# A change to a kernel

A Trainium2 kernel in Tile for eight cores. Each change is traced through the code before it is run; then its result is given, and at the end why.

## The inputs

From the reference program:

~~~python
kernel_name = 'mk_sandwich_d2_jaxref_r8_40702d'
~~~

The reference program's inputs, by name, type and shape, before any split over the cores:

~~~text
L0_attn_hidden_states: bfloat16 [2, 512, 256]
L0_attn_Wq: bfloat16 [256, 2048]
L0_attn_Wk: bfloat16 [256, 2048]
L0_attn_Wv: bfloat16 [256, 2048]
L0_attn_Wo: bfloat16 [2048, 256]
L0_attn_bo: bfloat16 [256]
L0_ffn_router_w: bfloat16 [256, 8]
L0_ffn_gate_w: bfloat16 [8, 256, 256]
L0_ffn_up_w: bfloat16 [8, 256, 256]
L0_ffn_down_w: bfloat16 [8, 256, 256]
L0_ffn_shared_gate_w: bfloat16 [256, 256]
L0_ffn_shared_up_w: bfloat16 [256, 256]
L0_ffn_shared_down_w: bfloat16 [256, 256]
L1_attn_Wqkv: bfloat16 [256, 384]
L1_attn_bqkv: bfloat16 [384]
L1_attn_Wo: bfloat16 [256, 256]
L1_attn_bo: bfloat16 [256]
L1_ffn_router_w: bfloat16 [256, 8]
L1_ffn_gate_w: bfloat16 [8, 256, 256]
L1_ffn_up_w: bfloat16 [8, 256, 256]
L1_ffn_down_w: bfloat16 [8, 256, 256]
L1_ffn_shared_gate_w: bfloat16 [256, 256]
L1_ffn_shared_up_w: bfloat16 [256, 256]
L1_ffn_shared_down_w: bfloat16 [256, 256]
~~~

## The kernel

This version passes the check below.

~~~python
from concourse import mybir
import concourse.bass as bass
from contextlib import ExitStack
F32 = mybir.dt.float32
BF = mybir.dt.bfloat16
FH = mybir.dt.float16
ALU = mybir.AluOpType
ACT = mybir.ActivationFunctionType
ET = mybir.EngineType
G = [list(range(8))]
EPS = 1e-5
KVS = 1.0 / 16.0
def input_shard_spec():
    hs = ("core_b", "hbm")
    return {
        "L0_attn_hidden_states": ("core_a", None, None),
        "L0_attn_Wk": (None, hs),
        "L0_attn_Wv": (None, hs),
    }
def kernel(tc, ins, outs):
    with tc.manual_schedule(engines={ET.PE, ET.Activation, ET.DVE, ET.Pool}):
        body(tc, ins, outs)
def body(tc, ins, outs):
    nc = tc.nc
    V, S, T, P, SY = nc.vector, nc.scalar, nc.tensor, nc.gpsimd, nc.sync
    with ExitStack() as ctx:
        cst = ctx.enter_context(tc.sbuf_pool(name="cst", bufs=1))
        hp_ = ctx.enter_context(tc.sbuf_pool(name="hp", bufs=3))
        def ct(name, shape, dt=FH):
            return cst.tile(shape, dt, name=name)
        pool = {}
        def pt_(name="pa"):
            return pool["p"].tile([128, 512], F32, name=name, tag="r", bufs=pool["n"])
        def keep(name):
            return pool["p"].tile([128, 512], F32, name=name, tag="k" + name, bufs=1)
        x = ins["L0_attn_hidden_states"]
        xb = ct("xb", [128, 4, 256], BF)
        xr = x[0].rearrange("(t p) d -> p t d", p=128)
        SY.dma_start(out=xb[:, 0:2], in_=xr[:, 0:2])
        wkv = ct("wkv", [128, 2, 1024], BF)
        S.dma_start(out=xb[:, 2:4], in_=xr[:, 2:4])
        SY.dma_start(out=wkv[:, :, 0:512], in_=ins["L0_attn_Wk"].rearrange("(k p) n -> p k n", p=128))
        S.dma_start(out=wkv[:, :, 512:1024], in_=ins["L0_attn_Wv"].rearrange("(k p) n -> p k n", p=128))
        wq = ct("wq", [128, 2, 2048], BF)
        SY.dma_start(out=wq[:], in_=ins["L0_attn_Wq"].rearrange("(k p) n -> p k n", p=128))
        wo = ct("wo", [128, 16, 256], BF)
        rwb = ct("rwb", [128, 4, 8], BF)
        for i, L in enumerate(("L0", "L1")):
            SY.dma_start(out=rwb[:, 2 * i:2 * i + 2], in_=ins[L + "_ffn_router_w"].rearrange("(k p) n -> p k n", p=128))
        wqkv = ct("wqkv", [128, 2, 384], BF)
        SY.dma_start(out=wqkv[:], in_=ins["L1_attn_Wqkv"].rearrange("(k p) n -> p k n", p=128))
        SY.dma_start(out=wo[:], in_=ins["L0_attn_Wo"].rearrange("(k p) n -> p k n", p=128))
        brow = ct("brow", [128, 896], BF)
        def load_ffn(L):
            w = {}
            gu = ct(L + "gu", [128, 9, 2, 2, 256], BF)
            dn = ct(L + "dn", [128, 9, 2, 256], BF)
            SY.dma_start(out=gu[:, 8, 0], in_=ins[L + "_ffn_shared_gate_w"].rearrange("(k p) n -> p k n", p=128))
            SY.dma_start(out=gu[:, 8, 1], in_=ins[L + "_ffn_shared_up_w"].rearrange("(k p) n -> p k n", p=128))
            SY.dma_start(out=dn[:, 8], in_=ins[L + "_ffn_shared_down_w"].rearrange("(k p) n -> p k n", p=128))
            for e in range(8):
                for q, nm in ((0, "gate"), (1, "up")):
                    SY.dma_start(out=gu[:, e, q], in_=ins[L + "_ffn_%s_w" % nm][e].rearrange("(k p) n -> p k n", p=128))
                SY.dma_start(out=dn[:, e], in_=ins[L + "_ffn_down_w"][e].rearrange("(k p) n -> p k n", p=128))
            w["gu"], w["dn"] = gu, dn
            return w
        zer = ct("zer", [128, 512], BF)
        V.memset(zer[:], 0.0)
        identf = ct("identf", [128, 128], F32)
        P.memset(identf[:], 0.0)
        P.affine_select(out=identf[:], in_=identf[:], compare_op=ALU.not_equal, fill=1.0, base=0,
                        pattern=[[-1, 128]], channel_multiplier=1)
        junk = ct("junk", [128, 8], F32)
        S.activation(out=junk[:], in_=zer[:, 0:8], func=ACT.Silu)
        mhalf = ct("mhalf", [128, 8], F32)
        V.memset(mhalf[:], -0.5)
        phalf = ct("phalf", [128, 1], F32)
        V.memset(phalf[:], 0.5)
        stt = ct("stt", [128, 13, 2, 6], F32)
        V.memset(stt[:, :, 1, :], 0.0)
        V.memset(stt[:, :, 1, 2:3], 256 * EPS)
        va = ct("va", [128, 4, 4, 2, 65])
        V.memset(va[:, :, :, :, 64:65], 1.0)
        pid_v = V.partition_id()
        ident = ct("ident", [128, 128])
        nident = ct("nident", [128, 128])
        V.tensor_scalar(out=nident[:], in0=identf[:], scalar1=-1.0, scalar2=None, op0=ALU.mult)
        V.tensor_copy(ident[:], identf[:])
        hident = ct("hident", [128, 128])
        P.memset(brow[:], 0.0)
        iota8 = ct("iota8", [128, 8], F32)
        P.iota(iota8[:], pattern=[[1, 8]], base=0, channel_multiplier=0, allow_small_or_imprecise_dtypes=True)
        stA = ExitStack()
        pool["p"] = stA.enter_context(tc.psum_pool(name="psA", bufs=1))
        pool["n"] = 5
        pool["w"] = "w"
        def warm(n, dep=None, cols=512):
            w = pool["p"].tile([128, 512], F32, name="warm", tag=pool["w"], bufs=pool["n"] if pool["w"] == "r" else 1)
            for i in range(n):
                T.matmul(out=w[0:128 if dep is None else dep.shape[1], 0:cols], lhsT=zer[:, 0:128] if dep is None else dep,
                         rhs=zer[:, 0:cols], start=True, stop=True)
        warm(8)
        si = [0]
        def ln_stats(src, nm, pw=True):
            i = si[0]
            si[0] += 1
            V.bn_stats(out=stt[:, i, 0, :], in_=src)
            mv = ct(nm + "mv", [128, 2], F32)
            V.bn_aggr(out=mv[:], in_=stt[:, i])
            rs = ct(nm + "rs", [128, 1], F32)
            P.tensor_tensor(out=rs[:], in0=mv[:, 1:2], in1=mhalf[:, 0:1], op=ALU.pow)
            return mv, rs
        def transp(dst, src_tiles, eng, nm, dt=FH, idn=None):
            pt = pt_("pt" + nm)
            pv = pt[:].bitcast(dt) if dt != F32 else pt[:]
            n = len(src_tiles)
            for i, s_ in enumerate(src_tiles):
                T.transpose(out=pv[:, i * 128:(i + 1) * 128], in_=s_, identity=(idn or ident)[:])
            if eng is S:
                S.copy(out=dst, in_=pv[:, 0:n * 128])
            else:
                V.tensor_copy(dst, pv[:, 0:n * 128])
        own = pid_v % 4
        b4 = (pid_v // 4) * 4
        mvA = ct("mvA", [128, 4, 2], F32)
        rsA = ct("rsA", [128, 4], F32)
        xn = ct("xn", [128, 4, 256])
        xT = ct("xT", [128, 4, 2, 128])
        def bn(t):
            V.bn_stats(out=stt[:, t, 0, :], in_=xb[:, t])
        def agg(t):
            V.bn_aggr(out=mvA[:, t], in_=stt[:, t])
            if t == 0:
                V.tensor_scalar(out=xn[:, t], in0=xb[:, t], scalar1=mvA[:, t, 0:1], scalar2=None, op0=ALU.subtract)
            else:
                S.activation(out=xn[:, t], in_=xb[:, t], func=ACT.Identity, scale=-1.0, bias=mvA[:, t, 0:1])
            if t % 2:
                P.tensor_tensor(out=rsA[:, t - 1:t + 1], in0=mvA[:, t - 1:t + 1, 1], in1=mhalf[:, 0:2], op=ALU.pow)
        si[0] = 4
        bn(0)
        agg(0)
        bn(1)
        bn(2)
        agg(1)
        bn(3)
        agg(2)
        agg(3)
        ka = ct("ka", [128, 4, 512])
        pkk = [keep("pkk0"), keep("pkk1")]
        pool["n"] = 5
        def trA(t):
            pt = pt_("ptA")
            for k in range(2):
                T.matmul(out=pt[:, k * 128:k * 128 + 128], lhsT=xn[:, t, k * 128:k * 128 + 128], rhs=(nident if t else ident)[:], start=True, stop=True)
            dst = xT[:, t].rearrange("p k n -> p (k n)")
            if t in (1, 2):
                V.tensor_copy(dst, pt[:, 0:256])
            else:
                S.copy(out=dst, in_=pt[:, 0:256])
        def kvproj(t):
            pk = pt_("pk")
            pvs = [pt_("pv")] if t < 3 else [pt_("pv"), pt_("pv")]
            n = 512 // len(pvs)
            for dk in range(2):
                T.matmul(out=pk[:], lhsT=xT[:, t, dk], rhs=wkv[:, dk, 0:512], start=dk == 0, stop=dk == 1)
            for i, p in enumerate(pvs):
                for dk in range(2):
                    T.matmul(out=p[:, 0:n], lhsT=xT[:, t, dk], rhs=wkv[:, dk, 512 + i * n:512 + (i + 1) * n], start=dk == 0, stop=dk == 1)
            S.activation(out=ka[:, t], in_=pk[:], func=ACT.Relu, scale=rsA[:, t:t + 1])
            for i, p in enumerate(pvs):
                dst = va[:, t, i * n // 128:(i + 1) * n // 128, :, 0:64]
                src = p[:, 0:n].rearrange("p (h a w) -> p h a w", a=2, w=64)
                if i:
                    S.activation(out=dst, in_=src, func=ACT.Copy, scale=rsA[:, t:t + 1])
                else:
                    V.tensor_scalar(out=dst, in0=src, scalar1=rsA[:, t:t + 1], scalar2=None, op0=ALU.mult)
        def kvmm(t):
            for h in range(4):
                T.matmul(out=pkk[h // 2][:, (h % 2) * 130:(h % 2) * 130 + 130], lhsT=ka[:, t, h * 128:(h + 1) * 128],
                         rhs=va[:, t, h].rearrange("p a w -> p (a w)"),
                         start=(t == 0 and h % 2 == 0), stop=t == 3, skip_group_check=True)
        SY.dma_start(out=brow[0:1, 0:256], in_=ins["L0_attn_bo"].rearrange("(o n) -> o n", o=1))
        SY.dma_start(out=brow[0:1, 256:640], in_=ins["L1_attn_bqkv"].rearrange("(o n) -> o n", o=1))
        SY.dma_start(out=brow[0:1, 640:896], in_=ins["L1_attn_bo"].rearrange("(o n) -> o n", o=1))
        e0 = ct("e0", [128, 128], BF)
        P.memset(e0[:], 0.0)
        P.memset(e0[0:1], 1.0)
        onesm = ct("onesm", [128, 128], F32)
        P.memset(onesm[:], 1.0 / 256)
        wqp = ct("wqp", [128, 2, 2, 4, 128], BF)
        wkp = ct("wkp", [128, 2, 2, 128], BF)
        bqp = ct("bqp", [128, 2, 4, 128], BF)
        bkp = ct("bkp", [128, 2, 128], BF)
        for t_ in (wqp, wkp, bqp, bkp):
            P.memset(t_[:], 0.0)
        rwf = {}
        rw0 = {}
        trA(0)
        trA(1)
        kvproj(0)
        trA(2)
        kvproj(1)
        trA(3)
        kvmm(0)
        kvproj(2)
        kvmm(1)
        kvproj(3)
        kvmm(2)
        xTo = ct("xTo", [128, 256])
        V.tensor_copy(xTo[:], xT[:, bass.ds(own, 1)].rearrange("p s k n -> p (s k n)"))
        kvmm(3)
        pay = ct("pay", [128, 4, 65])
        kvall = ct("kvall", [128, 8, 260])
        for b in range(2):
            for hh in range(2):
                src = pkk[b][64 * hh:64 * hh + 64, 0:260].rearrange("p (h w) -> p h w", w=130)[:, :, 65 * hh:65 * hh + 65]
                dst = pay[64 * hh:64 * hh + 64, 2 * b:2 * b + 2]
                if b == 0:
                    V.tensor_scalar(out=dst, in0=src, scalar1=KVS, scalar2=None, op0=ALU.mult)
                else:
                    S.mul(out=dst, in_=src, mul=KVS)
        with tc.collective(replica_groups=G, shared_outs=[kvall[:]], sems=1) as cc:
            inc = cc.remote_dma_broadcast_einops(kvall[:], pay[:].rearrange("p h w -> p (h w)"),
                                                 remote_sem=cc.sems[0], repeat="R p f -> S p R f")
            cc.wait_inc(cc.sems[0], inc, acquire=[kvall[:]])
        qT = ct("qT", [128, 16, 128])
        for i in range(4):
            pq = pt_("pq")
            for k in range(4):
                c = i * 4 + k
                for dk in range(2):
                    T.matmul(out=pq[:, k * 128:(k + 1) * 128], lhsT=wq[:, dk, c * 128:(c + 1) * 128],
                             rhs=xTo[:, dk * 128:dk * 128 + 128], start=dk == 0, stop=dk == 1)
            dst = qT[:, 4 * i:4 * i + 4].rearrange("p a b -> p (a b)")
            if i % 2:
                V.tensor_scalar(out=dst, in0=pq[:], scalar1=0.0, scalar2=None, op0=ALU.max)
            else:
                S.activation(out=dst, in_=pq[:], func=ACT.Relu)
        xo = ct("xo", [128, 256], BF)
        V.tensor_copy(xo[:], xb[:, bass.ds(own, 1)].rearrange("p s n -> p (s n)"))
        clipA = ct("clipA", [128, 1], F32)
        V.tensor_copy(clipA[:], mvA[:, bass.ds(own, 1), 1:2].rearrange("p s n -> p (s n)"))
        P.tensor_tensor(out=clipA[:], in0=clipA[:], in1=phalf[:], op=ALU.pow)
        P.tensor_scalar(out=clipA[:], in0=clipA[:], scalar1=1e-6 * KVS, scalar2=None, op0=ALU.mult)
        V.tensor_scalar(out=hident[:], in0=identf[:], scalar1=0.5, scalar2=None, op0=ALU.mult)
        for i, L in enumerate(("L0", "L1")):
            rw0[L] = ct(L + "rw0", [128, 2, 8], F32)
            V.tensor_copy(rw0[L][:], rwb[:, 2 * i:2 * i + 2])
        for dk in range(2):
            for v in range(2):
                P.tensor_copy(wqp[:, dk, v].rearrange("p r (j d) -> p r j d", d=32)[:, :, :, 0:8],
                              wqkv[:, dk, 0:256].rearrange("p (j v r d) -> p v r j d", v=2, r=4, d=8)[:, v])
                P.tensor_copy(wkp[:, dk, v].rearrange("p (j d) -> p j d", d=32)[:, :, 0:8],
                              wqkv[:, dk, 256:320].rearrange("p (j v d) -> p v j d", v=2, d=8)[:, v])
        for v in range(2):
            P.tensor_copy(bqp[0:1, v].rearrange("p r (j d) -> p r j d", d=32)[:, :, :, 0:8],
                          brow[0:1, 256:512].rearrange("p (j v r d) -> p v r j d", v=2, r=4, d=8)[:, v])
            P.tensor_copy(bkp[0:1, v].rearrange("p (j d) -> p j d", d=32)[:, :, 0:8],
                          brow[0:1, 512:576].rearrange("p (j v d) -> p v j d", v=2, d=8)[:, v])
        W0 = load_ffn("L0")
        wo1 = ct("wo1", [128, 2, 256], BF)
        SY.dma_start(out=wo1[:], in_=ins["L1_attn_Wo"].rearrange("(k p) n -> p k n", p=128))
        W1 = load_ffn("L1")
        warm(3)
        kvs = ct("kvs", [128, 16, 65])
        V.tensor_copy(kvs[:].rearrange("p h w -> p (h w)"), kvall[:, bass.ds(b4, 4)].rearrange("p s f -> p (s f)"))
        pn = [pt_("pn0"), pt_("pn1")]
        for c in range(16):
            for hh in range(2):
                sl = slice(64 * hh, 64 * hh + 64)
                T.matmul(out=pn[hh][:, c:c + 1], lhsT=qT[sl, c], rhs=kvs[sl, c, 64:65], start=True, stop=True)
        nrm = ct("nrm", [128, 2, 16], F32)
        for hh in range(2):
            V.tensor_scalar(out=nrm[:, hh], in0=pn[hh][:, 0:16], scalar1=clipA[:], scalar2=None, op0=ALU.max)
        V.reciprocal(nrm[:], nrm[:])
        on = ct("on", [128, 16, 2, 64])
        oT = ct("oT", [128, 16, 128])
        pool["n"] = 5
        pos = {}
        for q2 in range(2):
            pos[q2] = [pt_("po"), pt_("po")]
            for i in range(8):
                c = q2 * 8 + i
                for hh in range(2):
                    sl = slice(64 * hh, 64 * hh + 64)
                    T.matmul(out=pos[q2][hh][:, i * 64:(i + 1) * 64], lhsT=qT[sl, c], rhs=kvs[sl, c, 0:64], start=True, stop=True)
            for hh in range(2):
                if q2 == 1 and hh == 1:
                    for i in range(8):
                        S.activation(out=on[:, 8 + i, 1], in_=pos[1][1][:, i * 64:(i + 1) * 64], func=ACT.Copy, scale=nrm[:, 1, 8 + i:9 + i])
                    continue
                V.tensor_tensor(out=on[:, q2 * 8:q2 * 8 + 8, hh],
                                in0=pos[q2][hh][:].rearrange("p (h w) -> p h w", w=64),
                                in1=nrm[:, hh, q2 * 8:q2 * 8 + 8].unsqueeze(2).to_broadcast([128, 8, 64]), op=ALU.mult)
        warm(3)
        pr = pt_("pr")
        for i, L in enumerate(("L0", "L1")):
            for dk in range(2):
                T.matmul(out=pr[:, 8 * i:8 * i + 8], lhsT=onesm[:], rhs=rw0[L][:, dk], start=dk == 0, stop=dk == 1)
        pw = keep("pkk0")
        T.matmul(out=pw[:, 0:256], lhsT=e0[:], rhs=brow[:, 0:256], start=True, stop=False)
        for c8 in range(2):
            for h_ in range(2):
                pt = pt_("ptO")
                pv = pt[:, 0:256].bitcast(FH)
                for i in range(4):
                    T.transpose(out=pv[:, i * 128:(i + 1) * 128], in_=on[:, c8 * 8 + h_ * 4 + i].rearrange("p a b -> p (a b)"), identity=ident[:])
                dst = oT[:, c8 * 8 + h_ * 4:c8 * 8 + h_ * 4 + 4].rearrange("p a b -> p (a b)")
                if c8 == h_:
                    V.tensor_copy(dst, pv)
                else:
                    S.copy(out=dst, in_=pv)
        for c in range(16):
            T.matmul(out=pw[:, 0:256], lhsT=oT[:, c], rhs=wo[:, c], start=False, stop=c == 15)
        for i, L in enumerate(("L0", "L1")):
            rwf[L] = ct(L + "rwf", [128, 2, 8], F32)
            V.tensor_tensor(out=rwf[L][:], in0=rw0[L][:], in1=pr[:, 8 * i:8 * i + 8].unsqueeze(1).to_broadcast([128, 2, 8]),
                            op=ALU.subtract)
        bq8 = ct("bq8", [128, 2, 4], F32)
        bk2 = ct("bk2", [128, 2], F32)
        bv = ct("bv", [128, 64], F32)
        def gut(q):
            return pool["p"].tile([128, 512], F32, name="gu%d" % q, tag="gu%d" % q, bufs=3 - q)
        def bias_mm():
            pbq = gut(0)
            for v in range(2):
                for r in range(4):
                    T.matmul(out=pbq[:, v * 4 + r:v * 4 + r + 1], lhsT=bqp[:, v, r], rhs=e0[:, 0:1], start=True, stop=True)
                T.matmul(out=pbq[:, 8 + v:9 + v], lhsT=bkp[:, v], rhs=e0[:, 0:1], start=True, stop=True)
            T.matmul(out=pbq[:, 16:80], lhsT=e0[:], rhs=brow[:, 576:640], start=True, stop=True)
            return pbq
        def bias_copy(pbq):
            V.tensor_copy(bq8[:].rearrange("p v r -> p (v r)"), pbq[:, 0:8])
            V.tensor_copy(bk2[:], pbq[:, 8:10])
            V.tensor_copy(bv[:], pbq[:, 16:80])
        def residual(pw_ap, xprev, nm):
            mv, rs = ln_stats(pw_ap, nm)
            xa = ct(nm + "xa", [128, 256], F32)
            V.scalar_tensor_tensor(out=xa[:], in0=pw_ap, scalar=rs[:], in1=xprev, op0=ALU.mult, op1=ALU.add)
            xnew = ct(nm + "x", [128, 256], F32)
            def exact():
                nm_ = ct(nm + "nm", [128, 1], F32)
                P.tensor_tensor(out=nm_[:], in0=mv[:, 0:1], in1=rs[:], op=ALU.mult)
                P.tensor_scalar(out=xnew[:], in0=xa[:], scalar1=nm_[:], scalar2=None, op0=ALU.subtract)
            return xa, xnew, exact
        def moe(xin, exact, W, L, last=False):
            py = keep("py")
            xTf = ct(L + "xTf", [128, 2, 128], F32)
            transp(xTf[:].rearrange("p k n -> p (k n)"), [xin[:, 0:128], xin[:, 128:256]], S, L + "f", F32, identf)
            pl = pt_("pl")
            for dk in range(2):
                T.matmul(out=pl[:, 0:8], lhsT=xTf[:, dk], rhs=rwf[L][:, dk], start=dk == 0, stop=dk == 1)
            mv, rs = ln_stats(xin[:], L + "m")
            exact()
            xnh = ct(L + "xnh", [128, 256])
            V.tensor_scalar(out=xnh[:], in0=xin[:], scalar1=mv[:, 0:1], scalar2=None, op0=ALU.subtract)
            if L == "L0":
                pbq = bias_mm()
                warm(1)
            else:
                warm(2)
            hrs = ct(L + "hrs", [128, 1], F32)
            V.tensor_scalar(out=hrs[:], in0=rs[:], scalar1=0.5, scalar2=None, op0=ALU.mult)
            th8 = ct(L + "th8", [128, 8], F32)
            S.activation(out=th8[:], in_=pl[:, 0:8], func=ACT.Tanh, scale=hrs[:])
            m8 = ct(L + "m8", [128, 8], F32)
            dr = ct(L + "dr", [128, 128])
            V.tensor_scalar(out=dr[:], in0=ident[:], scalar1=rs[:], scalar2=None, op0=ALU.mult)
            pxb = gut(1)
            for dk in range(2):
                T.matmul(out=pxb[:, dk * 128:dk * 128 + 128], lhsT=xnh[:, dk * 128:dk * 128 + 128], rhs=dr[:], start=True, stop=True)
            xTb = ct(L + "xTb", [128, 2, 128])
            S.copy(out=xTb[:].rearrange("p k n -> p (k n)"), in_=pxb[:, 0:256])
            th = ct(L + "th", [128, 8], F32)
            V.max(out=th[:], in_=th8[:])
            dsc = ct(L + "dsc", [128, 128])
            V.scalar_tensor_tensor(out=dsc[:], in0=dr[:], scalar=th[:, 0:1], in1=dr[:], op0=ALU.mult, op1=ALU.add)
            V.max(out=m8[:], in_=pl[:, 0:8])
            pxs = gut(1)
            for dk in range(2):
                T.matmul(out=pxs[:, dk * 128:dk * 128 + 128], lhsT=xnh[:, dk * 128:dk * 128 + 128], rhs=dsc[:], start=True, stop=True)
            xsT = ct(L + "xsT", [128, 2, 128])
            ix = ct(L + "ix", [128, 8], mybir.dt.uint32)
            V.max_index(out=ix[:], in_max=m8[:], in_values=pl[:, 0:8])
            V.tensor_copy(xsT[:].rearrange("p k n -> p (k n)"), pxs[:, 0:256])
            ixf = ct(L + "ixf", [128, 1], F32)
            V.tensor_copy(ixf[:], ix[:, 0:1])
            mask = ct(L + "mask", [128, 8])
            V.tensor_scalar(out=mask[:], in0=iota8[:], scalar1=ixf[:], scalar2=None, op0=ALU.is_equal)
            M = ct(L + "M", [128, 8, 128])
            first = [True]
            pg = {}
            def gu(e, q):
                xt = xTb if e == 8 else xsT
                pg[e, q] = gut(q)
                for f in range(2):
                    for dk in range(2):
                        T.matmul(out=pg[e, q][:, f * 128:f * 128 + 128],
                                 lhsT=W["gu"][:, e, q, dk, f * 128:f * 128 + 128],
                                 rhs=xt[:, dk], start=dk == 0, stop=dk == 1)
            def silu(e):
                sg = hp_.tile([128, 2, 128], FH, name="sg", tag="sg")
                S.activation(out=sg[:].rearrange("p f t -> p (f t)"), in_=pg[e, 0][:, 0:256], func=ACT.Silu, scale=1.0 if e == 8 else 0.5)
                return sg
            def msk(e, sg):
                sm = hp_.tile([128, 2, 128], FH, name="sm", tag="sm")
                V.tensor_tensor(out=sm[:], in0=sg[:], in1=M[:, e].unsqueeze(1).to_broadcast([128, 2, 128]), op=ALU.mult)
                return sm
            def hid(e, sm):
                h = hp_.tile([128, 2, 128], FH, name="h", tag="h")
                if e == 7:
                    for f in range(2):
                        V.tensor_tensor(out=h[:, f], in0=pg[e, 1][:, f * 128:f * 128 + 128], in1=sm[:, f], op=ALU.mult)
                else:
                    V.tensor_tensor(out=h[:].rearrange("p f t -> p (f t)"), in0=pg[e, 1][:, 0:256],
                                    in1=sm[:].rearrange("p f t -> p (f t)"), op=ALU.mult)
                return h
            def down(e, hm):
                for f in range(2):
                    T.matmul(out=py[:, 0:256], lhsT=hm[:, f], rhs=W["dn"][:, e, f], start=first[0], stop=(e == 7 and f == 1))
                    first[0] = False
            def masks(i):
                pm = pt_("pm")
                for e in range(4):
                    T.matmul(out=pm[:, e * 128:e * 128 + 128], lhsT=mask[:, i * 4 + e:i * 4 + e + 1].to_broadcast([128, 128]),
                             rhs=hident[:], start=True, stop=True)
                return pm
            def mcopy(i, pm):
                S.copy(out=M[:, i * 4:i * 4 + 4].rearrange("p e t -> p (e t)"), in_=pm[:])
            gu(8, 0)
            gu(8, 1)
            if L == "L0":
                bias_copy(pbq)
            gu(0, 0)
            gu(0, 1)
            sg8 = silu(8)
            pm0 = masks(0)
            hm8 = hid(8, sg8)
            mcopy(0, pm0)
            gu(1, 0)
            gu(1, 1)
            sg = silu(0)
            sm = {0: msk(0, sg)}
            down(8, hm8)
            gu(2, 0)
            sg = silu(1)
            pm1 = masks(1)
            mcopy(1, pm1)
            hm = hid(0, sm[0])
            sm[1] = msk(1, sg)
            sg = silu(2)
            for e in range(8):
                if e < 6:
                    gu(e + 2, 1)
                if e < 5:
                    gu(e + 3, 0)
                hn = hid(e + 1, sm[e + 1]) if e < 7 else None
                if e < 6:
                    sm[e + 2] = msk(e + 2, sg)
                if e < 5:
                    sg = silu(e + 3)
                down(e, hm)
                hm = hn
            if not last:
                S.activation(out=junk[:], in_=sg[:, 0, 0:8], func=ACT.Exp)
                warm(12)
            return py[:, 0:256]
        x1a, x1, ex1 = residual(pw[:, 0:256], xo[:], "r0")
        warm(6)
        stA.close()
        stM = ExitStack()
        pool["p"] = stM.enter_context(tc.psum_pool(name="psM", bufs=1))
        pool["n"] = 2
        pool["w"] = "r"
        pyo = moe(x1a, ex1, W0, "L0")
        x2a, x2, ex2 = residual(pyo, x1[:], "r1")
        mv, rs = ln_stats(x2a[:], "c")
        ex2()
        stM.close()
        stC = ExitStack()
        psC = stC.enter_context(tc.psum_pool(name="psC", bufs=1))
        pool["w"] = "w"
        pool["p"] = psC
        def psc2(name):
            return psC.tile([128, 1024], F32, name=name, tag="psc", bufs=3)
        xc = ct("xc", [128, 256])
        V.tensor_scalar(out=xc[:], in0=x2a[:], scalar1=mv[:, 0:1], scalar2=None, op0=ALU.subtract)
        drc = ct("drc", [128, 128])
        V.tensor_scalar(out=drc[:], in0=ident[:], scalar1=rs[:], scalar2=None, op0=ALU.mult)
        xcT = ct("xcT", [128, 2, 128])
        pxc = psc2("pxc")
        for dk in range(2):
            T.matmul(out=pxc[:, dk * 128:dk * 128 + 128], lhsT=xc[:, dk * 128:dk * 128 + 128], rhs=drc[:], start=True, stop=True)
        V.tensor_copy(xcT[:].rearrange("p k n -> p (k n)"), pxc[:, 0:256])
        kvp = ct("kvp", [128, 320])
        qc = ct("qc", [128, 2, 4, 128])
        def qproj(v, tiles):
            for r2 in range(2):
                for r in range(2):
                    for dk in range(2):
                        T.matmul(out=tiles[r2][:, r * 128:r * 128 + 128], lhsT=wqp[:, dk, v, 2 * r2 + r], rhs=xcT[:, dk],
                                 start=dk == 0, stop=dk == 1)
                V.tensor_tensor(out=qc[:, v, 2 * r2:2 * r2 + 2], in0=tiles[r2].rearrange("p (r t) -> p r t", r=2),
                                in1=bq8[:, v, 2 * r2:2 * r2 + 2].unsqueeze(2).to_broadcast([128, 2, 128]), op=ALU.add)
        pk2 = psc2("pk2")
        pk3 = psc2("pk3")
        def qtiles():
            return [psC.tile([128, 512], F32, name="qt" + t, tag=t, bufs=1)[:, 0:256] for t in ("av", "w")]
        qproj(0, qtiles())
        for v in range(2):
            for dk in range(2):
                T.matmul(out=(pk3 if v else pk2)[:, 0:128], lhsT=wkp[:, dk, v], rhs=xcT[:, dk], start=dk == 0, stop=dk == 1)
            S.activation(out=kvp[:, v * 128:v * 128 + 128], in_=(pk3 if v else pk2)[:, 0:128], func=ACT.Identity, bias=bk2[:, v:v + 1])
        for dk in range(2):
            T.matmul(out=pk2[:, 512:576], lhsT=xcT[:, dk], rhs=wqkv[:, dk, 320:384], start=dk == 0, stop=dk == 1)
        V.tensor_tensor(out=kvp[:, 256:320], in0=pk2[:, 512:576], in1=bv[:], op=ALU.add)
        kva = ct("kva", [128, 8, 320])
        with tc.collective(replica_groups=G, shared_outs=[kva[:]], sems=1) as cc:
            inc = cc.remote_dma_broadcast_einops(kva[:], kvp[:], remote_sem=cc.sems[0], repeat="R p f -> S p R f")
            cc.wait_inc(cc.sems[0], inc, acquire=[kva[:]])
        v9 = ct("v9", [128, 4, 8, 9])
        kc = ct("kc", [128, 4, 2, 128])
        SCL = 1.0 / (8.0 ** 0.5)
        units = [(kt, v, jp) for kt in range(4) for v in range(2) for jp in range(2)]
        def scores(u):
            kt, v, jp = units[u]
            psc = psC.tile([128, 1024], F32, name="psc", tag="psc", bufs=3)
            for i in range(2):
                j = jp * 2 + i
                kk = kvp[32 * j:32 * j + 8, v * 128:v * 128 + 128] if kt == 0 else kc[32 * j:32 * j + 8, kt, v]
                T.matmul(out=psc[:, i * 512:i * 512 + 512], lhsT=kk,
                         rhs=qc[32 * j:32 * j + 8, v].rearrange("p r t -> p (r t)"), start=True, stop=True)
            return psc
        def av_mm(u, pe):
            kt, v, jp = units[u]
            for i in range(2):
                g = (jp * 2 + i) * 2 + v
                for r in range(4):
                    h = 4 * g + r
                    T.matmul(out=av[:, h * 9:h * 9 + 9], lhsT=pe[:, i, r * 128:r * 128 + 128], rhs=v9[:, kt, g],
                             start=(u == 0 and i == 0 and r == 0), stop=kt == 3, skip_group_check=True)
        pend = [scores(0), scores(1)]
        qproj(1, qtiles())
        V.memset(v9[:, :, :, 8:9], 1.0)
        V.tensor_copy(v9[:, 0, :, 0:8], kvp[:, 256:320].rearrange("p (g d) -> p g d", d=8))
        for i in range(1, 4):
            sl = bass.ds(b4 + (own + i) % 4, 1)
            V.tensor_copy(kc[:, i].rearrange("p v t -> p (v t)"), kva[:, sl, 0:256].rearrange("p s f -> p (s f)"))
            V.tensor_copy(v9[:, i, :, 0:8], kva[:, sl, 256:320].rearrange("p s (g d) -> p (s g) d", d=8))
        pend.append(scores(2))
        av = psC.tile([128, 512], F32, name="av", tag="av", bufs=1)
        for u in range(16):
            psc = pend.pop(0)
            pe = hp_.tile([128, 2, 512], BF, name="pe", tag="pe")
            S.activation(out=pe[:].rearrange("p a b -> p (a b)"), in_=psc[:], func=ACT.Exp, scale=SCL)
            if u + 3 < 16:
                pend.append(scores(u + 3))
            if u in (11, 12, 13):
                warm(2)
            if u == 14:
                warm(1)
            av_mm(u, pe)
        warm(2)
        S.activation(out=junk[:], in_=pe[:, 0, 0:8], func=ACT.Silu)
        stC.close()
        stD = ctx.enter_context(ExitStack())
        rd = ct("rd", [128, 32], F32)
        a3 = av[:, 0:288].rearrange("p (h w) -> p h w", w=9)
        V.reciprocal(rd[:], a3[:, :, 8])
        oc = ct("oc", [128, 32, 8])
        V.tensor_tensor(out=oc[:], in0=a3[:, :, 0:8], in1=rd[:].unsqueeze(2).to_broadcast([128, 32, 8]), op=ALU.mult)
        pool["p"] = stD.enter_context(tc.psum_pool(name="psD", bufs=1))
        pool["w"] = "r"
        ocT = ct("ocT", [128, 2, 128])
        ocf = oc[:].rearrange("p h d -> p (h d)")
        pw2 = pt_("pw2")
        T.matmul(out=pw2[:, 0:256], lhsT=e0[:], rhs=brow[:, 640:896], start=True, stop=False)
        transp(ocT[:].rearrange("p k n -> p (k n)"), [ocf[:, 0:128], ocf[:, 128:256]], V, "oc")
        for k in range(2):
            T.matmul(out=pw2[:, 0:256], lhsT=ocT[:, k], rhs=wo1[:, k], start=False, stop=k == 1)
        x3a, x3, ex3 = residual(pw2[:, 0:256], x2[:], "r2")
        warm(4)
        pyo = moe(x3a, ex3, W1, "L1", last=True)
        mv, rs = ln_stats(pyo, "fin")
        y = ct("finy", [128, 256], F32)
        V.tensor_scalar(out=y[:], in0=pyo, scalar1=mv[:, 0:1], scalar2=None, op0=ALU.subtract)
        fin = ct("fin", [128, 256], BF)
        V.scalar_tensor_tensor(out=fin[:], in0=y[:], scalar=rs[:], in1=x3[:], op0=ALU.mult, op1=ALU.add)
        fall = ct("fall", [128, 8, 256], BF)
        ov = outs[0][:].rearrange("b (t p) d -> p (b t) d", p=128)
        with tc.collective(replica_groups=G, shared_outs=[fall[:]], sems=4) as cc:
            for i in range(4):
                sl = slice(32 * i, 32 * i + 32)
                inc = cc.remote_dma_broadcast_einops(fall[sl], fin[sl], remote_sem=cc.sems[i], repeat="R p f -> S p R f")
            for i, q in enumerate((SY, S, SY, S)):
                sl = slice(32 * i, 32 * i + 32)
                cc.wait_inc(cc.sems[i], inc, acquire=[fall[sl]])
                q.dma_start(out=ov[sl], in_=fall[sl])
~~~

## The check

Each version is built for the chip and then run in the instruction-level simulator with its race detector on. The run must end, and the outputs must be finite and agree with the reference within bounds. A version can fail by a data race, a semaphore race, a deadlock, NaN or inf, wrong values, a read of memory that it has not written, or a refusal by the build. The simulator fills memory that was never written with NaN and refuses most reads of bytes that still belong to an earlier tile. Tile gives a tile its slot at its first write; tiles of one tag take their slots in the order in which the code first writes them, while other ready work may be reordered; a deadlock over slots is found when the kernel is built.

## Change 1, to the kernel above

~~~diff
--- before.py
+++ after.py
@@ -10,6 +10,7 @@
 G = [list(range(8))]
 EPS = 1e-5
 KVS = 1.0 / 16.0
+GU = (4, 6, 8, 10, 11, 12)
 def input_shard_spec():
     hs = ("core_b", "hbm")
     return {
@@ -76,6 +77,12 @@
         V.memset(mhalf[:], -0.5)
         phalf = ct("phalf", [128, 1], F32)
         V.memset(phalf[:], 0.5)
+        blk4 = ct("blk4", [128, 4], BF)
+        V.memset(blk4[:], 0.0)
+        for j in range(4):
+            V.memset(blk4[32 * j:32 * j + 32, j:j + 1], 1.0)
+        one4 = ct("one4", [4, 1], BF)
+        V.memset(one4[:], 1.0)
         stt = ct("stt", [128, 13, 2, 6], F32)
         V.memset(stt[:, :, 1, :], 0.0)
         V.memset(stt[:, :, 1, 2:3], 256 * EPS)
@@ -531,14 +538,87 @@
                 T.matmul(out=psc[:, i * 512:i * 512 + 512], lhsT=kk,
                          rhs=qc[32 * j:32 * j + 8, v].rearrange("p r t -> p (r t)"), start=True, stop=True)
             return psc
-        def av_mm(u, pe):
-            kt, v, jp = units[u]
+        def av_mm(unit, pe, first=False):
+            kt, v, jp = unit
             for i in range(2):
                 g = (jp * 2 + i) * 2 + v
                 for r in range(4):
                     h = 4 * g + r
                     T.matmul(out=av[:, h * 9:h * 9 + 9], lhsT=pe[:, i, r * 128:r * 128 + 128], rhs=v9[:, kt, g],
-                             start=(u == 0 and i == 0 and r == 0), stop=kt == 3, skip_group_check=True)
+                             start=first and i == 0 and r == 0, stop=kt == 3, skip_group_check=True)
+        sqq = ct("sqq", [128, 2, 512], BF)
+        sqk = ct("sqk", [128, 1024], BF)
+        mx = ct("mx", [4, 4], F32)
+        sf = ct("sf", [4, 1], BF)
+        fl = ct("fl", [1, 1], mybir.dt.int32)
+        def norm2(i, src):
+            pn2 = psC.tile([128, 512], F32, name="pn2", tag="w", bufs=1)
+            T.matmul(out=pn2[0:4, :], lhsT=blk4[:], rhs=src, start=True, stop=True)
+            V.tensor_reduce(out=mx[:, i:i + 1], in_=pn2[0:4, :], axis=mybir.AxisListType.X, op=ALU.max)
+        def guard(step):
+            if step == 0:
+                for v in range(2):
+                    f = qc[:, v].rearrange("p r t -> p (r t)")
+                    V.tensor_tensor(out=sqq[:, v], in0=f, in1=f, op=ALU.mult)
+                V.tensor_tensor(out=sqk[:, 0:256], in0=kvp[:, 0:256], in1=kvp[:, 0:256], op=ALU.mult)
+                f = kc[:, 1:4].rearrange("p k v t -> p (k v t)")
+                V.tensor_tensor(out=sqk[:, 256:1024], in0=f, in1=f, op=ALU.mult)
+            elif step <= 2:
+                norm2(step - 1, sqq[:, step - 1])
+            elif step <= 4:
+                norm2(step - 1, sqk[:, (step - 3) * 512:(step - 2) * 512])
+            elif step == 5:
+                m2 = ct("m2", [4, 2], F32)
+                for i in range(2):
+                    V.tensor_reduce(out=m2[:, i:i + 1], in_=mx[:, 2 * i:2 * i + 2], axis=mybir.AxisListType.X, op=ALU.max)
+                mp = ct("mp", [4, 1], F32)
+                V.tensor_tensor(out=mp[:], in0=m2[:, 0:1], in1=m2[:, 1:2], op=ALU.mult)
+                V.tensor_scalar(out=sf[:], in0=mp[:], scalar1=60.0 * 60.0 * 8.0, scalar2=None, op0=ALU.is_le)
+                pf = psC.tile([128, 512], F32, name="pf", tag="w", bufs=1)
+                T.matmul(out=pf[0:1, 0:1], lhsT=sf[:], rhs=one4[:], start=True, stop=True)
+                V.tensor_scalar(out=fl[:], in0=pf[0:1, 0:1], scalar1=3.5, scalar2=None, op0=ALU.is_lt)
+        def shifted():
+            m32 = ct("m32", [128, 32], F32)
+            def kk(kt, j, v):
+                return kvp[32 * j:32 * j + 8, v * 128:v * 128 + 128] if kt == 0 else kc[32 * j:32 * j + 8, kt, v]
+            for h in range(32):
+                g, r = h // 4, h % 4
+                j, v = g // 2, g % 2
+                psm = psC.tile([128, 1024], F32, name="psm", tag="psc", bufs=3)
+                for kt in range(4):
+                    T.matmul(out=psm[:, kt * 128:kt * 128 + 128], lhsT=qc[32 * j:32 * j + 8, v, r], rhs=kk(kt, j, v),
+                             start=True, stop=True)
+                V.tensor_reduce(out=m32[:, h:h + 1], in_=psm[:, 0:512], axis=mybir.AxisListType.X, op=ALU.max)
+            mh = ct("mh", [128, 32], BF)
+            ml = ct("ml", [128, 32], F32)
+            V.tensor_copy(mh[:], m32[:])
+            V.tensor_tensor(out=ml[:], in0=m32[:], in1=mh[:], op=ALU.subtract)
+            mhf = ct("mhf", [128, 32], F32)
+            V.tensor_copy(mhf[:], mh[:])
+            nones = ct("nones", [128, 128], BF)
+            V.memset(nones[:], -1.0)
+            dg = ct("dg", [128, 2, 8, 128], BF)
+            for v in range(2):
+                for jp in range(2):
+                    for i in range(2):
+                        for r in range(4):
+                            h = 4 * ((jp * 2 + i) * 2 + v) + r
+                            for p, src in enumerate((mhf, ml)):
+                                V.tensor_scalar(out=dg[:, p, i * 4 + r], in0=identf[:], scalar1=src[:, h:h + 1], scalar2=None, op0=ALU.mult)
+                    for kt in range(4):
+                        psc = psC.tile([128, 1024], F32, name="psc", tag="psc", bufs=3)
+                        for i in range(2):
+                            j = jp * 2 + i
+                            o = psc[:, i * 512:i * 512 + 512]
+                            T.matmul(out=o, lhsT=kk(kt, j, v), rhs=qc[32 * j:32 * j + 8, v].rearrange("p r t -> p (r t)"),
+                                     start=True, stop=False)
+                            for p in range(2):
+                                T.matmul(out=o, lhsT=nones[:], rhs=dg[:, p, i * 4:i * 4 + 4].rearrange("p r t -> p (r t)"),
+                                         start=False, stop=p == 1)
+                        pe = hp_.tile([128, 2, 512], BF, name="pe", tag="pe")
+                        S.activation(out=pe[:].rearrange("p a b -> p (a b)"), in_=psc[:], func=ACT.Exp, scale=SCL)
+                        av_mm((kt, v, jp), pe, first=(v == 0 and jp == 0 and kt == 0))
+            S.activation(out=junk[:], in_=zer[:, 0:8], func=ACT.Silu)
         pend = [scores(0), scores(1)]
         qproj(1, qtiles())
         V.memset(v9[:, :, :, 8:9], 1.0)
@@ -555,13 +635,20 @@
             S.activation(out=pe[:].rearrange("p a b -> p (a b)"), in_=psc[:], func=ACT.Exp, scale=SCL)
             if u + 3 < 16:
                 pend.append(scores(u + 3))
-            if u in (11, 12, 13):
+            if u in GU:
+                guard(GU.index(u))
+            if u in (12, 13):
                 warm(2)
             if u == 14:
                 warm(1)
-            av_mm(u, pe)
+            av_mm(units[u], pe, first=u == 0)
+        S.activation(out=junk[:], in_=pe[:, 0, 0:8], func=ACT.Silu)
+        idx = {ET.PE: T.value_load(fl[:], min_val=0, max_val=1), ET.Activation: S.value_load(fl[:], min_val=0, max_val=1),
+               ET.DVE: V.value_load(fl[:], min_val=0, max_val=1)}
+        for arm in tc.Switch(idx, 2):
+            if arm:
+                shifted()
         warm(2)
-        S.activation(out=junk[:], in_=pe[:, 0, 0:8], func=ACT.Silu)
         stC.close()
         stD = ctx.enter_context(ExitStack())
         rd = ct("rd", [128, 32], F32)
~~~

### Trace

1. Hunks in order.
 - `GU = (4, 6, 8, 10, 11, 12)`: the loop trips at which guard steps run.
 - New constants: `blk4` [128,4] BF, `one4` [4,1] BF.
 - `av_mm` now takes a unit tuple and `first`.
 - New tiles `sqq`, `sqk`, `mx`, `sf`, `fl`; new functions `norm2` and `guard` (PSUM tag "w"), and `shifted` (tags "psc" and "pe", bank of `av`).
 - The loop calls `guard`; `warm(2)` at u=11 goes; the Silu on `junk` moves ahead of `value_load` and `tc.Switch`, with `warm(2)` after them.

2. Constants. `V.memset(blk4[:], 0.0)`, then four memsets at partitions 0, 32, 64 and 96, column j. All 128x4 elements are written, in order on DVE, before u=6. `one4` is filled whole. The start partitions are quadrant starts, and the 2-byte elements are element aligned. Both have a writer before their first read.

3. PSUM space. psC holds "psc" 3 x 4 KiB = 6 banks, "av" 1, "w" 1: 8 of 8. `pn2` and `pf` are [128,512] F32 in tag "w", bufs=1, one bank each; `psm` is [128,1024] in tag "psc". No new tag appears, so the total stays at 8.

4. Guard step 0, u=4. It reads `qc[:, v]` for v=0,1, `kvp[:, 0:256]` and `kc[:, 1:4]`. Is any row of these unwritten, given that only rows 32j..32j+7 matter? `qproj` writes all 128 rows of both v before the loop, and the padding rows are zero weights plus zero bias (`P.memset(t_[:], 0.0)`). `kvp` columns 0:256 are written by the two Identity activations. `kc[:, 1..3]` is copied over all partitions from `kva`; `kc[:,0]` is never written, and the slice starts at 1. `sqk` gets 0:256 and 256:1024, and 3*2*128=768 matches. Everything read is written.

5. Guard steps 1 to 4, u=6, 8, 10, 11. `T.matmul(out=pn2[0:4, :], lhsT=blk4[:], rhs=src` has K=128, M=4, N=512: one bank exactly, both operands BF. DVE reduces [4,512] to `mx[:, i:i+1]`. Indices: steps 1,2 give i=0,1 (q), steps 3,4 give i=2,3 (`sqk` 0:512, 512:1024). All four columns are filled before step 5 reads `mx[:, 2*i:2*i+2]`.

6. Can tag "w" close a cycle? Its writes go: `qt` of `qproj(0)` and of `qproj(1)`, pn2 x4, `pf`, then the warm tiles of u=12, 13, 14 and the one after the Switch. At u=8 PE's pn2 needs the reduce of u=6 finished; that reduce needs only PE's earlier pn2 matmul. At u=12 `pf` needs `sf`, which needs DVE arithmetic on `mx`; `warm(2)` then needs DVE's write of `fl`, which reads `pf`. Every DVE operation and every PE one here waits only on instructions that stand earlier. `scores(4)`, traced at u=1, already waits for `kc`, so waiting for `kc` adds no new edge. The order is acyclic.

7. Flag arithmetic. `sf` is 1 where max|q|^2 * max|k|^2 <= 28800; with SCL^2 = 1/8 this bounds the scaled score by 60. `lhsT=sf[:]` [4,1] and `rhs=one4[:]` [4,1] give one sum in `pf[0:1, 0:1]`. Four ones give 4.0, and `is_lt` 3.5 gives 0; any failure gives at most 3, hence 1. `fl` is int32, written whole, and 0 or 1 fits `min_val=0, max_val=1`. A block j mixes both v and all r, which only loosens the bound.

8. Main `av_mm`. u=0 passes `first=True`, so `start` is set at i=0, r=0 only, once in the `av` bank. u=7 is (1,1,1): no start, and the columns accumulate. u=15 is (3,1,1): `stop` true. This equals the former expression. Guard matmuls use bank "w", so their `start=True` clears no bit of `av`.

9. Arm 1, maxima. Trip h=0: g=0, j=0, v=0, r=0; h=13: g=3, j=1, v=1, r=1; h=31: g=7, j=3, v=1, r=3. Four matmuls from rows 32j..32j+7 write psm columns 0:512, one bank and one row tile; DVE reduces to `m32[:, h]`, query on partitions. Slots rotate through 3, each freed by the main loop's Exp for h=0, 1, 2 and from h=3 on by a reduce already issued for an earlier h. All 32 columns are written before `mh`.

10. Arm 1, shift. `dg[:, p, i*4+r]` is identity times the maximum, and h there is 4*((jp*2+i)*2+v)+r, matching step 9. `nones` times `dg` gives -m[t] on every key row, so Exp sees SCL*(s-m). The high and low parts keep m to about 16 bits. Does the 8-row matmul followed by K=128 in one bank count as two row tiles colliding? The Trainium skill forbids different row tiles in one bank at once; it also states that matmuls start and complete in program order, and the full-height matmul includes row group j, so it is no disjoint tile beside it. Start goes with the first of three, per bank. Rewriting `dg` for the next jp waits for its PE readers, a dependency between tracked tiles.

11. Arm 1, accumulator. `first=(v == 0 and jp == 0 and kt == 0)` sets start once, at h=0's columns, clearing the whole bank's bits on all four quadrants. The other 31 heads then overwrite at kt=0 and add at kt=1..3, so the sums of the unshifted pass do not survive. `kc` is read only for kt>=1, `kvp` for kt=0. Either arm leaves a valid `av`.

12. The Switch. Engines in the arm: T for matmuls, V for reduces, copies and memset, S for Exp and the Silu. The dict has PE, Activation and DVE, which covers them; Pool and SP issue nothing there. `value_load` reads `fl`, written at u=12, three trips earlier. The internals of `tc.Switch` are not printed, and neither is how it joins tile state after an arm that may be skipped.

13. Moved Silu. `S.activation(out=junk[:], in_=pe[:, 0, 0:8], func=ACT.Silu)` reads the u=15 `pe` before any arm tile could take its slot. `shifted` ends with a Silu too, reading `zer`, written at the start. Later `junk` writes are on the same engine. The arm's new `pe` uses the 3-slot tag whose readers are PE matmuls already issued.

14. SBUF space. Growth: `sqq` 2048 + `sqk` 2048 + `dg` 4096 + `nones` 256 and under 1 KiB of small tiles, about 9 KiB. The largest holders are two FFN sets of 27,648 bytes, `wq` and `wo` 8192 each, and `kva` 5120; all tiles come to roughly 150 KiB, well below 208 KiB.

15. Weighing. No fault was found on either arm. The riskiest new access is the read of `fl` into registers of three engines followed by the branch; the line `idx = {ET.PE: T.value_load(fl[:]...` covers every engine the arm uses, and the flag is written by then. The remaining doubt is the unprinted behaviour of the Switch under the manual schedule. Forecast: it should pass.

Verdict before the run: it passes the check (chance of passing: 73 in 100).

### Result

The version passed the check.

## Why change 1 passed

A near version deadlocked:

~~~text
concourse.bass_interp.DeadlockException: Deadlock detected!
Tile pe_1411 (needed by I-1185, BassTileSwitchBlock from kernel.py::646) is waiting for a slot of tag 'pe' (without tag= or offset=, a tile's tag is its name) of pool 'hp' (bufs=3); only 1 of that tag's slots is held (by pe_1148), but this control-flow block can't start until as many are free as its body uses.
If the tiles on a line above must be live at the same time, raise bufs= for their tag or give some of them another tag.
Core 0, ins I-1725, InstMatmult from kernel.py::107 deadlocked waiting for instruction I-1185, BassTileSwitchBlock from kernel.py::646 to start in instruction I-1725
[cut]
~~~

From that version to this one:

~~~diff
--- before.py
+++ after.py
@@ -619,4 +619,5 @@
                         S.activation(out=pe[:].rearrange("p a b -> p (a b)"), in_=psc[:], func=ACT.Exp, scale=SCL)
                         av_mm((kt, v, jp), pe, first=(v == 0 and jp == 0 and kt == 0))
+            S.activation(out=junk[:], in_=zer[:, 0:8], func=ACT.Silu)
         pend = [scores(0), scores(1)]
         qproj(1, qtiles())
@@ -642,4 +643,5 @@
                 warm(1)
             av_mm(units[u], pe, first=u == 0)
+        S.activation(out=junk[:], in_=pe[:, 0, 0:8], func=ACT.Silu)
         idx = {ET.PE: T.value_load(fl[:], min_val=0, max_val=1), ET.Activation: S.value_load(fl[:], min_val=0, max_val=1),
                ET.DVE: V.value_load(fl[:], min_val=0, max_val=1)}
@@ -648,5 +650,4 @@
                 shifted()
         warm(2)
-        S.activation(out=junk[:], in_=pe[:, 0, 0:8], func=ACT.Silu)
         stC.close()
         stD = ctx.enter_context(ExitStack())
~~~

The place most likely to break is the `pe` slot across the Switch. The body of `shifted()` writes 16 `pe` tiles (2 v, 2 jp, 4 kt) on a tag with `bufs=3`. The rule comes from the message: a control-flow block "can't start until as many are free as its body uses", even though only one slot was held, by `pe_1148`, likely the tile of u=15.

A tile is released only after all its accessors. In the near version one of these, `S.activation(out=junk[:], in_=pe[:, 0, 0:8], func=ACT.Silu)`, stood after the Switch and `warm(2)`. Under `manual_schedule` Activation reaches it only past the block. The block therefore waits for the slot, the slot for the Silu, and the Silu for the block. The blocked matmul `I-1725` is likely `warm(2)`, queued on PE behind the same block.

Here the Silu precedes `idx`, so the last tile's readers, that Silu and the `av_mm` matmuls, all come before the block and all three slots can come free. The Silu on `zer[:, 0:8]` at the end of `shifted()` appears to restore the activation table after the arm's Exp; it plays no part in the deadlock.

On a chip. No chip run of this version is shown, and a pass in the simulator leaves that open.

The trace in hindsight. The forecast was right. Step 13 comes nearest: it saw that the moved Silu reads `pe` before the block, but not that the block must find its slots free at the start. Step 15 then named `fl` as the riskiest access instead.

Step 13, "whose readers are PE matmuls already issued": the u=15 tile also has Activation's Silu as a reader, the one that decides.

Step 14, "all tiles come to roughly 150 KiB": a recount gives about 178 KiB, still under 208.

Step 10's row-tile closing is inference, and step 12 rested on the unprinted Switch. The pass settles that the Switch builds. The printed result does not say which arm ran, so the shifted arm's values may be not run.

To carry over. When, under `manual_schedule`, a control-flow block's body uses at least as many tiles of a tag as the tag has slots, check that every access to an earlier tile of that tag that the body does not use, on any engine that the schedule lists and the block uses, stands before the block. Under that schedule such an access left after it keeps a slot, and the block cannot start if its body needs that slot too.
